# A change to a kernel

A Trainium2 kernel in raw Bass. Each change is traced through the code before it is run; then its result is given, and at the end why.

## The inputs

The reference program's inputs, by name, type and shape:

~~~text
x: float32 [10000, 512]
src: int32 [5000]
dst: int32 [5000]
edge_attr_64: float32 [5000, 64]
L0_gnn_W_e: float32 [64, 512]
L0_gnn_b_e: float32 [512]
L0_gnn_W1: float32 [512, 1024]
L0_gnn_b1: float32 [1024]
L0_gnn_g1: float32 [1024]
L0_gnn_beta1: float32 [1024]
L0_gnn_W2: float32 [1024, 512]
L0_gnn_b2: float32 [512]
L0_gnn_g2: float32 [512]
L0_gnn_beta2: float32 [512]
L0_gnn_eps: float32 []
L0_ffn_controller: float32 [512, 16, 4]
L0_ffn_f1: float32 [512, 16, 4, 32]
L0_ffn_f2: float32 [16, 4, 32, 512]
~~~

## The kernel

This version passes the check below. Parts that the changes do not touch are left out, as marked.

~~~python
import numpy as np
import concourse.bass as bass
from concourse import mybir
from contextlib import ExitStack
F32 = mybir.dt.float32
F32R = mybir.dt.float32r
I32 = mybir.dt.int32
ALU = mybir.AluOpType
ACT = mybir.ActivationFunctionType
AX = mybir.AxisListType
N, H = 10000, 512
E, ED = 5000, 64
P = 128
KH = H // P
F = 2 * H
KF = F // P
EPS = 1e-5
# ... lines 18 to 24 stand in the diff
CW = 500
NCH = N // CW
SUB = 4
RT = CW // SUB
GT = 16
NE, NS, FF = 16, 4, 32
ES = NE * NS
GB = P // GT
TB = 8
BW = TB * P
NB = -(-N // BW)
NT = -(-N // P)
TL = NT - (NB - 1) * TB
F2P = 4
QB = ES // GT
GH = GB // 2
SLOTS = 12
HP = P // 2
XB = 2
def wait_apart(eng, met, *waits):
    found = [(sem, value if isinstance(value, int) else eng.to_reg(value)) for sem, value in waits]
    eng.wait_ge(*met)
    for sem, value in found:
        eng.wait_ge(sem, value)
def edge_aggregate(nc, sem, psum, ident, x, src, dst, edge_attr, W_e, b_e, agg, W1, w1, vectors, vec, w2, first):
    with ExitStack() as ctx:
        def sb(name, shape, dt=F32):
            return ctx.enter_context(nc.sbuf_tensor(name, shape, dt))
        zeros = first["at"][0][:, :, :].rearrange("p j h -> p (j h)")
        web = sb("web", [ED + 1, H])
        before = sb("before", [P, EW * EP])
        trash, mhalf = sb("trash", [P, EW]), sb("mhalf_e", [P, EW])
        scol, dcol = sb("scol", [P, ET], I32), sb("dcol", [P, ET], I32)
        ea = sb("ea", [EP, ET, ED])
        dcolf, cnt = sb("dcolf", [P, ET]), sb("cnt", [P, ET])
# ... lines 60 to 70 stand in the diff
        wld, const = sem("edge_w_loaded"), sem("edge_const")
        zeroed = [sem(f"zeroed{i}") for i in range(ZQ)]
        vld, w1ld, w1h, w1l = sem("vectors_loaded"), sem("w1_loaded"), sem("w1_hi_done"), sem("w1_lo_done")
# ... lines 74 to 92 stand in the diff
                sp.wait_ge(const, 2)
                sp.dma_start(scol[0:EP, :], src.rearrange("(p i) -> p i", i=ET)).then_inc(lds, 16)
                sp.dma_start(dcol[0:EP, :], dst.rearrange("(p i) -> p i", i=ET)).then_inc(ldd, 16)
                attr = edge_attr.rearrange("(p i) d -> p i d", i=ET)
                for p0, p1 in ((0, EP // 16 * 16), (EP // 16 * 16, EP)):
                    sp.dma_start(ea[p0:p1, :, :], attr[p0:p1]).then_inc(lde, 16)
                sp.dma_start(web[0:ED, :], W_e).then_inc(wld, 16)
                sp.dma_start(web[ED:ED + 1, :], b_e.rearrange("(a n) -> a n", a=1)).then_inc(wld, 16)
                sp.wait_ge(zr, 1)
                for i, (c0, c1) in enumerate(pieces):
                    if i >= ZQ:
                        sp.wait_ge(zeroed[i % ZQ], 16 * (i // ZQ))
# ... lines 105 to 125 stand in the diff
                    act.wait_ge(tpr, w + 1)
# ... lines 127 to 141 stand in the diff
                    for t in window(w):
                        act.wait_ge(cpr, t + 1)
# ... lines 144 to 156 stand in the diff
                nc.gpsimd.iota(dcol[:, :].rearrange("p (w i) -> p w i", i=EW), pattern=[[0, EN], [P, EW]], base=N,
# ... lines 158 to 164 stand in the diff
                nc.gpsimd.memset(mhalf[:, :], -0.5).then_inc(const, 1)
                pool.wait_ge(const, 6)
                nc.gpsimd.memset(eaT[ED:ED + 1, :, :], 1.0).then_inc(const, 1)
# ... lines 168 to 181 stand in the diff
                    nc.gpsimd.tensor_tensor(rs[0:EP, a:b], ve[0:EP, a:b], mhalf[0:EP, :], ALU.pow).then_inc(rst, 1)
                def scatter(w):
                    pool.wait_ge(ix, w + 1)
                    if w >= 1:
                        pool.wait_ge(sca, 16 * EW * w)
                    for t in window(w):
                        pool.wait_ge(cbr, t + 1)
                        nc.gpsimd.indirect_dma_start(
# ... lines 190 to 207 stand in the diff
                                                ALU.pow).then_inc(first["rst"], 1)
            @block.vector
            def _(dve):
                nc.vector.memset(zeros[:, :], 0.0).then_inc(zr, 1)
                nc.vector.memset(comb[:, :, :], 0.0).then_inc(zr, 1)
                dve.wait_ge(ldd, 16)
                dve.wait_ge(const, CONST)
                nc.vector.tensor_copy(dcolf[:, :], dcol[:, :]).then_inc(dcf, 1)
                dve.wait_ge(dcf, 1)
                dve.wait_ge(zr, 2)
                def matches(w):
                    a, b = w * EW, (w + 1) * EW
                    dve.wait_ge(drp, w + 1)
                    if w >= 3:
# ... lines 222 to 280 stand in the diff
                dve.wait_ge(vld, 16 * len(vec))
                nc.vector.tensor_scalar_add(first["ope"][:, :], vec["eps"][:, :], 1.0).then_inc(first["opr"], 1)
                dve.wait_ge(first["opr"], 1)
                chunk_normalize(nc, dve, first, 0, 0)
            @block.tensor
            def _(pe):
                def turn(w):
                    if w >= 1:
                        pe.wait_ge(etr, w)
                    for t in window(w):
                        j = t % EW
                        last = nc.tensor.transpose(tp[0:ED, j * EP:(j + 1) * EP], ea[:, t, :], ident[0:EP, 0:EP])
                    last.then_inc(tpr, 1)
                def spread(w):
                    if w >= 1:
                        pe.wait_ge(sl, EW * w)
                    for t in window(w):
                        j = t % EW
                        last = nc.tensor.transpose(drow[0:EP, j * EP:(j + 1) * EP], dcolf[0:EP, t:t + 1].to_broadcast([EP, EP]),
                                                   ident[0:EP, 0:EP])
                    last.then_inc(drp, 1)
                def embed(w):
                    pe.wait_ge(etr, w + 1)
                    for t in window(w):
                        j = t % EW
                        if t >= EW:
                            pe.wait_ge(prr, t - EW + 1)
# ... lines 308 to 313 stand in the diff
                        if t >= 2:
                            pe.wait_ge(cbr, t - 1)
                        for i in range(j, EW):
                            s = (w % 2) * EW + i
                            pick = sel[w % 3][i][0:EP, j * EP:(j + 1) * EP]
                            nc.tensor.matmul(cps[t % 2][0:EP, :], pick, mhi[0:EP, s, :], start=(i == j), stop=False)
                            last = nc.tensor.matmul(cps[t % 2][0:EP, :], pick, mlo[0:EP, s, :], start=False,
                                                    stop=(i == EW - 1))
                        last.then_inc(cpr, 1)
                pe.wait_ge(dcf, 1)
                spread(0)
                pe.wait_ge(lde, 32)
                turn(0)
                pe.wait_ge(wld, 32)
                pe.wait_ge(const, CONST)
                spread(1)
                embed(0)
                for w in range(EN):
                    if w + 2 < EN:
                        spread(w + 2)
                    if w + 1 < EN:
# ... lines 335 to 340 stand in the diff
    for j in range(SUB):
        nc.vector.bn_stats(st[0:RT, j, :], xt[b][0:RT, j, :]).then_inc(first["bst"], 1)
    for j in range(SUB):
        wait_apart(dve, (first["ldx"][b], 32), (first["bst"], c * SUB + j + 1))
        nc.vector.bn_aggr(mv[0:RT, j, :], st[0:RT, j, :]).then_inc(first["bag"], 1)
    dve.wait_ge(first["bag"], c * SUB + SUB)
    nc.vector.tensor_scalar_add(ve[0:RT, :], mv[0:RT, :, 1], EPS).then_inc(first["vpe"], 1)
def chunk_normalize(nc, dve, first, c, b):
    xt, ht, mv, rs, rse = first["xt"], first["ht"], first["mv"], first["rs"], first["rse"]
    dve.wait_ge(first["rst"], c + 1)
    nc.vector.tensor_scalar(rse[0:RT, :], rs[0:RT, :], first["ope"][0:RT, 0:1], None, ALU.mult).then_inc(first["rsd"], 1)
    dve.wait_ge(first["rsd"], c + 1)
    if not (isinstance(c, int) and c < 1):
        dve.wait_ge(first["tpr"], c * KH)
    for j in range(SUB):
        nc.vector.tensor_scalar(ht[0:RT, j, :], xt[b][0:RT, j, :], mv[0:RT, j, 0:1], rse[0:RT, j:j + 1],
                                ALU.subtract, ALU.mult).then_inc(first["nrm"], 1)
def split_weight(dve, whole, hi, lo, hi_done, lo_done, k):
    nc_v = dve
    nc_v.tensor_copy(hi[:, k, :], whole[:, k, :]).then_inc(hi_done, 1)
    dve.wait_ge(hi_done, k + 1)
    nc_v.tensor_tensor(lo[:, k, :], whole[:, k, :], hi[:, k, :].bitcast(F32), ALU.subtract).then_inc(lo_done, 1)
# ... lines 363 to 371 left out
def gnn_up(nc, sem, psum, ident, mhalf, x, agg, w1, vec, h1T, stats1, W2, w2, first, norm):
    with ExitStack() as ctx:
        def sb(name, shape, dt=F32):
            return ctx.enter_context(nc.sbuf_tensor(name, shape, dt))
        whi, wlo = w1["hi"], w1["lo"]
        b1c = vec["b1"]
        xt, ht, ve, rs = first["xt"], first["ht"], first["ve"], first["rs"]
        at = first["at"]
        scratch = sb("table_scratch", [P, 1])
        hhi = [sb(f"hhi{i}", [P, KH, CW], F32R) for i in range(2)]
        hlo = [sb(f"hlo{i}", [P, KH, CW], F32R) for i in range(2)]
        h1o = [sb(f"h1o{i}", [P, KF, CW]) for i in range(2)]
        tb, mb = psum[0:KH], psum[4:8]
        w2ld, w2h, w2l = sem("w2_loaded"), sem("w2_hi_done"), sem("w2_lo_done")
        ldx = first["ldx"]
# ... lines 387 to 389 left out
        vpe, rst, nrm, tpr = first["vpe"], first["rst"], first["nrm"], first["tpr"]
# ... lines 391 to 393 left out
        def span(c):
            return bass.ds(c * CW, CW)
        def chunks(eng, body):
            body(1, 1)
            body(2, 0)
            with eng.Fori(1, (NCH - 2) // 2) as it:
# ... lines 400 to 404 left out
        with nc.Block() as block:
            @block.sync
            def _(sp):
                def load(c, b):
                    if not static(c, 2):
                        sp.wait_ge(hrd, (c - 1) * SUB)
                    for table, to, done in ((x, xt, ldx), (agg, at, lda)):
                        rows = table[span(c), :].rearrange("(j p) h -> p j h", p=RT)
                        for p0, p1 in ((0, RT // 16 * 16), (RT // 16 * 16, RT)):
                            sp.dma_start(to[b][p0:p1, :, :], rows[p0:p1]).then_inc(done[b], 16)
# ... lines 415 to 418 left out
                sp.dma_start(w2["whole"][:, :, :], W2.rearrange("(k p) n -> p k n", p=P)).then_inc(w2ld, 16)
# ... lines 420 to 437 left out
            def _(pool):
                def root(c, b):
                    pool.wait_ge(vpe, c + 1)
                    nc.gpsimd.tensor_tensor(rs[0:RT, :], ve[0:RT, :], mhalf[0:RT, 0:SUB], ALU.pow).then_inc(rst, 1)
                def body(c, b):
                    root(c, b)
                    if isinstance(c, int) and c <= 2:
                        half = range((c - 1) * KF // 2, c * KF // 2)
                        pool.wait_ge(w2ld, 16)
                        for k in half:
                            nc.gpsimd.tensor_copy(w2["hi"][:, k, :], w2["whole"][:, k, :]).then_inc(w2h, 1)
                        for k in half:
                            pool.wait_ge(w2h, k + 1)
                            nc.gpsimd.tensor_tensor(w2["lo"][:, k, :], w2["whole"][:, k, :],
                                                    w2["hi"][:, k, :].bitcast(F32), ALU.subtract).then_inc(w2l, 1)
# ... lines 453 to 456 left out
            def _(dve):
                def prepare(c, b):
                    if not static(c, 1):
                        chunk_statistics(nc, dve, first, c, b)
                        chunk_normalize(nc, dve, first, c, b)
                        dve.wait_ge(lda[b], c * 16 if b == 0 else (c - b) * 16 + 32)
                    for j in range(SUB):
                        if static(c, 1):
                            dve.wait_ge(first["ldj"][j], 32)
                        dve.wait_ge(nrm, c * SUB + j + 1)
                        nc.vector.tensor_tensor(ht[0:RT, j, :], ht[0:RT, j, :], at[b][0:RT, j, :], ALU.add).then_inc(hrd, 1)
                def low(c, b):
                    if not static(c, 2):
                        dve.wait_ge(mmr, (c - 1) * KF)
                    for k in range(KH):
                        dve.wait_ge(hir, c * KH + k + 1)
                        nc.vector.tensor_tensor(hlo[b][:, k, :], tb[k][:, 0:CW], hhi[b][:, k, :].bitcast(F32),
                                                ALU.subtract).then_inc(lor, 1)
                def stats(c, b, m0, m1):
                    for m in range(m0, m1):
                        dve.wait_ge(evr, c * KF + m + 1)
                        nc.vector.bn_stats(stats1[:, m, bass.ds(c * 6, 6)], h1o[b][:, m, :]).then_inc(str_, 1)
# ... lines 479 to 492 left out
            def _(act):
                def high(c, b):
                    if not static(c, 2):
                        act.wait_ge(mmr, (c - 1) * KF)
                    for k in range(KH):
                        act.wait_ge(tpr, c * KH + k + 1)
                        nc.scalar.activation(hhi[b][:, k, :], tb[k][:, 0:CW], ACT.Copy).then_inc(hir, 1)
                def evict(c, b, m0, m1):
# ... lines 501 to 506 left out
                    for m in range(m0, m1):
                        act.wait_ge(mmr, c * KF + m + 1)
                        nc.scalar.activation(h1o[b][:, m, :], mb[m % 4][:, 0:CW], ACT.Identity,
                                             bias=b1c[:, m:m + 1]).then_inc(evr, 1)
# ... lines 511 to 520 left out
            def _(pe):
                def turn(c, b):
                    if static(c, 1):
                        for j in range(SUB):
                            pe.wait_ge(hrd, j + 1)
                            for k in range(KH):
                                last = nc.tensor.transpose(tb[k][:, j * RT:(j + 1) * RT],
                                                           ht[0:RT, j, k * P:(k + 1) * P], ident[0:RT, 0:RT])
                                if j == SUB - 1:
                                    last.then_inc(tpr, 1)
                        return
                    pe.wait_ge(hrd, (c + 1) * SUB)
                    pe.wait_ge(lor, c * KH)
                    for k in range(KH):
                        for j in range(SUB):
                            last = nc.tensor.transpose(tb[k][:, j * RT:(j + 1) * RT], ht[0:RT, j, k * P:(k + 1) * P],
                                                       ident[0:RT, 0:RT])
                        last.then_inc(tpr, 1)
                def multiply(c, b, m0, m1):
                    if m0 == 0 and static(c, 1):
                        product_by_chunk(nc, [mb[m][:, 0:CW] for m in range(m0, m1)], whi, wlo, hhi[b], hlo[b], KH,
                                         lambda k: pe.wait_ge(lor, k + 1), mmr)
                        return
                    if m0 == 0:
                        pe.wait_ge(lor, (c + 1) * KH)
                    for m in range(m0, m1):
# ... lines 547 to 553 stand in the diff
                    turn(c, b)
                    multiply(c - 1, 1 - b, 4, KF)
                chunks(pe, body)
                multiply(NCH - 1, 1, 0, KF)
def keep_clock(nc, bank, ident, n):
    for _ in range(n):
        nc.tensor.matmul(bank[:, 0:P], ident[:, :], ident[:, :], start=True, stop=True)
def product_by_chunk(nc, outs, w_hi, w_lo, a_hi, a_lo, chunks, ready, done):
    for k in range(chunks):
        ready(k)
        for m, out in enumerate(outs):
            cols = slice(m * P, (m + 1) * P)
            nc.tensor.matmul(out, w_hi[:, k, cols], a_hi[:, k, :], start=(k == 0), stop=False)
            nc.tensor.matmul(out, w_hi[:, k, cols], a_lo[:, k, :], start=False, stop=False)
            last = nc.tensor.matmul(out, w_lo[:, k, cols], a_hi[:, k, :], start=False, stop=(k == chunks - 1))
# ... lines 569 to 572 left out
def norm_root(nc, pool, norm, mhalf):
    pool.wait_ge(norm["vpe"], 1)
    nc.gpsimd.tensor_tensor(norm["rs"][:, :], norm["ve"][:, :], mhalf[:, 0:norm["n"]], ALU.pow).then_inc(norm["rst"], 1)
def norm_finish(nc, dve, norm, gam, bet, n):
    mv, ve, rs, sc, sh = norm["mv"], norm["ve"], norm["rs"], norm["sc"], norm["sh"]
# ... lines 578 to 580 left out
    nc.vector.tensor_tensor(sc[:, :], gam[:, :], rs[:, :], ALU.mult).then_inc(norm["scr"], 1)
    dve.wait_ge(norm["scr"], 1)
    nc.vector.tensor_tensor(rs[:, :], mv[:, :, 0], sc[:, :], ALU.mult).then_inc(norm["tmr"], 1)
    dve.wait_ge(norm["tmr"], 1)
    nc.vector.tensor_tensor(sh[:, :], bet[:, :], rs[:, :], ALU.subtract).then_inc(norm["shr"], 1)
    dve.wait_ge(norm["shr"], 1)
def gnn_down(nc, sem, psum, ident, mhalf, h1T, vec, w2, h2T, stats2, norm, norm2, f1, f1s, wf1, h2first, ldh2):
    with ExitStack() as ctx:
        def sb(name, shape, dt=F32):
            return ctx.enter_context(nc.sbuf_tensor(name, shape, dt))
        whi, wlo = w2["hi"], w2["lo"]
        b2c, sc, sh = vec["b2"], norm["sc"], norm["sh"]
        h1 = [sb(f"h1in{i}", [P, KF, CW]) for i in range(2)]
        aw = sb("a_whole", [P, KF, CW])
        ahi = [sb(f"ahi{i}", [P, KF, CW], F32R) for i in range(2)]
        alo = [sb(f"alo{i}", [P, KF, CW], F32R) for i in range(2)]
        h2o = [sb(f"h2o{i}", [P, KH, CW]) for i in range(2)]
# ... lines 598 to 604 left out
        def span(c):
            return bass.ds(c * CW, CW)
        def static(c, least):
            return isinstance(c, int) and c < least
        def chunks(eng, body):
            body(0, 0)
            body(1, 1)
            with eng.Fori(1, NCH // 2) as it:
# ... lines 613 to 616 left out
        with nc.Block() as block:
# ... lines 618 to 650 left out
            def _(dve):
                def low(c, b):
                    if not static(c, 2):
                        dve.wait_ge(mmr, (c - 1) * KH)
                    for k in range(KF):
                        dve.wait_ge(hir, c * KF + k + 1)
                        nc.vector.tensor_tensor(alo[b][:, k, :], aw[:, k, :], ahi[b][:, k, :].bitcast(F32),
                                                ALU.subtract).then_inc(lor, 1)
                def stats(c, b, m0=0, m1=KH):
                    for m in range(m0, m1):
                        dve.wait_ge(evr, c * KH + m + 1)
                        nc.vector.bn_stats(stats2[:, m, bass.ds(c * 6, 6)], h2o[b][:, m, :]).then_inc(str_, 1)
# ... lines 663 to 676 left out
            def _(act):
                act.wait_ge(norm["shr"], 1)
                def nonlinear(c, b):
# ... lines 680 to 683 left out
                    for k in range(KF):
# ... lines 685 to 688 left out
                        nc.scalar.activation(aw[:, k, :], h1[b][:, k, :], ACT.Silu, bias=sh[:, k:k + 1],
                                             scale=sc[:, k:k + 1]).then_inc(awr, 1)
                        act.wait_ge(awr, c * KF + k + 1)
                        nc.scalar.activation(ahi[b][:, k, :], aw[:, k, :], ACT.Copy).then_inc(hir, 1)
                def evict(c, b):
# ... lines 694 to 696 left out
                    for m in range(KH):
                        act.wait_ge(mmr, c * KH + m + 1)
                        nc.scalar.activation(h2o[b][:, m, :], psum[(4 * b + m)][:, 0:CW], ACT.Identity,
                                             bias=b2c[:, m:m + 1]).then_inc(evr, 1)
# ... lines 701 to 710 left out
            def _(pe):
                def multiply(c, b):
                    if static(c, 1):
                        keep_clock(nc, psum[7], ident, 20)
                        product_by_chunk(nc, [psum[m][:, 0:CW] for m in range(KH)], whi, wlo, ahi[b], alo[b], KF,
# ... lines 716 to 718 left out
                    for m in range(KH):
                        if not static(c, 2):
                            pe.wait_ge(evr, (c - 2) * KH + m + 1)
                        product(nc, psum[4 * b + m][:, 0:CW], whi, wlo, ahi[b], alo[b], KF, m).then_inc(mmr, 1)
                chunks(pe, multiply)
def mixture(nc, sem, psum, ident, mhalf, x, h2T, x1d, seld, controller, f1s, f2, out, stats2, norm2, wf1, h2first, ldh):
    with ExitStack() as ctx:
        def sb(name, shape, dt=F32):
            return ctx.enter_context(nc.sbuf_tensor(name, shape, dt))
        f2s = sb("f2s", [P, NE, H])
# ... lines 729 to 734 left out
        x1 = [sb(f"x1_{i}", [P, H]) for i in range(XB)]
        st, mv = sb("st2", [P, 6]), sb("mvx", [P, 2])
        ve, rs = sb("vex", [P, 1]), sb("rsx", [P, 1])
        xn = [sb(f"xn2_{i}", [P, H]) for i in range(2)]
        xhi = [sb(f"xn2_hi{i}", [P, H], F32R) for i in range(2)]
        xlo = [sb(f"xn2_lo{i}", [P, H], F32R) for i in range(2)]
# ... lines 741 to 747 left out
        ihi = [sb(f"inter_hi{i}", [P, H], F32R) for i in range(QB)]
        ilo = [sb(f"inter_lo{i}", [P, H], F32R) for i in range(QB)]
        x1b = [sb(f"x1_back{i}", [P, H]) for i in range(2)]
# ... lines 751 to 768 left out
        bst, bag, vpe, rst = sem("x1_stats"), sem("x1_meanvar"), sem("x1_var_eps"), sem("x1_rstd")
# ... lines 770 to 784 left out
        def row(k, j):
            if k * TB + j >= (NB - 1) * TB:
                j += (k - (NB - 1)) * TB
                return N - TL * P + j * P
# ... lines 789 to 791 left out
        def blocks(eng, body):
# ... lines 793 to 811 left out
        def schedule(front, back):
# ... lines 813 to 835 left out
            for m in range(max(tiles(front), tiles(back))):
# ... lines 837 to 844 left out
                if behind:
                    yield "rows", m
# ... lines 847 to 963 left out
        with nc.Block() as block:
            @block.sync
            def _(sp):
# ... lines 967 to 969 left out
                def load_h(k, p):
# ... lines 971 to 974 left out
                    sp.dma_start(h2[p % 2][:, :, 0:width], h2T[:, :, bass.ds(row(k, 2 * p), width)].rearrange("m p n -> p m n"))\
                        .then_inc(ldh[p % 2], 16)
                def load_x(k, j):
# ... lines 978 to 980 left out
                    sp.dma_start(x1[t % XB][:, :], x[bass.ds(row(k, j), P), :]).then_inc(ldx[t % XB], 16)
                def store_x1(k, j):
                    t = k * TB + j
                    sp.wait_ge(x1r, t + 1)
                    sp.dma_start(x1d[bass.ds(t * P, P), :], x1[t % XB][:, :]).then_inc(x1s[t % XB], 16)
                def load_back(kb, j):
# ... lines 987 to 990 left out
                    sp.dma_start(x1b[j % 2][:, :], x1d[bass.ds(t * P, P), :]).then_inc(ldb[j % 2], 16)
                def store_selection(k, p):
# ... lines 993 to 999 left out
                    slot = q % (SLOTS // 2) * 2 * ES * GB * P
                    sp.dma_start(bass.AP(seld.tensor, slot, [[GB * P, n], [P + GT, GB], [1, GT]]),
# ... lines 1002 to 1009 left out
                def store_out(kb, j):
                    t = kb * TB + j
                    sp.wait_ge(otr, t + 1)
                    sp.dma_start(out[bass.ds(row(kb, j), P), :], x1b[j % 2][:, :]).then_inc(ots[j % 2], 16)
# ... lines 1014 to 1048 left out
            def _(pool):
# ... lines 1050 to 1053 left out
                def root(k, j):
                    t = k * TB + j
                    pool.wait_ge(vpe, t + 1)
                    nc.gpsimd.tensor_tensor(rs[:, :], ve[:, :], mhalf[:, 0:1], ALU.pow).then_inc(rst, 1)
                def split(k, j):
# ... lines 1059 to 1063 left out
                    nc.gpsimd.tensor_tensor(xlo[j % 2][:, :], xn[j % 2][:, :], xhi[j % 2][:, :].bitcast(F32),
                                            ALU.subtract).then_inc(xlr, 1)
                def body(k, kb):
                    for what, n in schedule(k, kb):
                        if what == "stats":
                            root(k, n)
# ... lines 1070 to 1076 left out
            def _(dve):
                def constants():
# ... lines 1079 to 1081 left out
                    nc.vector.tensor_copy(eye[:, :], ident[:, :]).then_inc(cstv, 1)
# ... lines 1083 to 1088 left out
                    nc.vector.tensor_scalar(mtg[:, :], gid[:, 0:GH], pqf[:, 0:1], None, ALU.is_equal).then_inc(cstv, 1)
                def new_tile(k, j):
# ... lines 1091 to 1093 left out
                    nc.vector.tensor_tensor(x1[t % XB][:, :], x1[t % XB][:, :], bA[:, :], ALU.add).then_inc(x1r, 1)
                def statistics(k, j):
                    t = k * TB + j
                    dve.wait_ge(x1r, t + 1)
                    nc.vector.bn_stats(st[:, :], x1[t % XB][:, :]).then_inc(bst, 1)
                    dve.wait_ge(bst, t + 1)
                    nc.vector.bn_aggr(mv[:, :], st[:, :]).then_inc(bag, 1)
                    dve.wait_ge(bag, t + 1)
                    nc.vector.tensor_scalar_add(ve[:, :], mv[:, 1:2], EPS).then_inc(vpe, 1)
                def normalize(k, j):
                    t = k * TB + j
                    dve.wait_ge(rst, t + 1)
                    if not static(t, 2):
                        dve.wait_ge(t2, t - 1)
                        dve.wait_ge(xlr, t - 1)
                    nc.vector.tensor_scalar(xn[t % 2][:, :], x1[t % XB][:, :], mv[:, 0:1], rs[:, 0:1],
                                            ALU.subtract, ALU.mult).then_inc(xnr, 1)
                def select(k, p):
# ... lines 1112 to 1116 left out
                    nc.vector.tensor_tensor(lg3, bL[0:n, :].rearrange("p (g t) -> p g t", t=GT),
                                            tie[0:n, :].unsqueeze(1).to_broadcast([n, GB, GT]), ALU.add).then_inc(lgr, 1)
# ... lines 1119 to 1124 left out
                    nc.vector.tensor_tensor(pn[q % 2][0:n, :].rearrange("p (g t) -> p g t", t=GT), lg3,
                                            mx[0:n, :].unsqueeze(2).to_broadcast([n, GB, GT]), ALU.is_equal).then_inc(pnr, 1)
                def spread(k, p):
# ... lines 1128 to 1131 left out
                    nc.vector.tensor_tensor(pbd[:, 0:n, :, :].rearrange("p a e g -> p (a e) g"),
                                            bP[:, 0:n * ES].unsqueeze(2).to_broadcast([P, n * ES, GH]),
                                            mtg[:, :].unsqueeze(1).to_broadcast([P, n * ES, GH]), ALU.mult).then_inc(pbr, 1)
# ... lines 1135 to 1140 left out
                def inter_low(kb, u):
# ... lines 1142 to 1145 left out
                    nc.vector.tensor_tensor(ilo[b][:, :], bI[b][:, :], ihi[b][:, :].bitcast(F32),
                                            ALU.subtract).then_inc(ilr, 1)
                def result(kb, j):
# ... lines 1149 to 1151 left out
                    nc.vector.tensor_tensor(x1b[j % 2][:, :], bF[:, :], x1b[j % 2][:, :], ALU.add).then_inc(otr, 1)
# ... lines 1153 to 1185 left out
            def _(act):
                act.wait_ge(norm2["shr"], 1)
                def nonlinear(k, p, c0, c1):
# ... lines 1189 to 1191 left out
                    for c in range(c0, c1):
                        nc.scalar.activation(h2[p % 2][:, c, 0:width], h2[p % 2][:, c, 0:width], ACT.Silu, bias=sh[:, c:c + 1],
                                             scale=sc[:, c:c + 1]).then_inc(gr, 1)
                def to_yT(k, kb, j, c, r):
                    t = k * TB + j
                    act.wait_ge(yp, t * KH + c + r + 1)
                    nc.scalar.activation(yT[:, c:c + 2, :, j * GB + r * GH:j * GB + (r + 1) * GH],
                                         bank_pairs(kb, j)[c // 2][r][:, :].rearrange("p (c e g) -> p c e g", c=2, g=GH), ACT.Copy).then_inc(yr, 1)
                def body(k, kb):
                    for what, n in schedule(k, kb):
# ... lines 1202 to 1210 left out
                        if what == "unit":
# ... lines 1212 to 1215 left out
                            nc.scalar.activation(ihi[b][:, :], bI[b][:, :], ACT.Copy).then_inc(ihr, 1)
                        if what == "turn_x":
# ... lines 1218 to 1221 left out
                            nc.scalar.activation(xT[:, n % 2, :, :], bB[:, :].rearrange("p (k n) -> p k n", n=P),
                                                 ACT.Copy).then_inc(xTr, 1)
                        if what == "inner":
# ... lines 1225 to 1227 left out
                            for s in range(1, NS, 2):
                                relu(nc.scalar.activation, n[1], s, ACT.Relu).then_inc(ina, 1)
                blocks(act, body)
            @block.tensor
            def _(pe):
# ... lines 1233 to 1266 left out
                def sums(k, kb, j):
# ... lines 1268 to 1275 left out
                    for h, pair in enumerate(bank_pairs(kb, j)):
# ... lines 1277 to 1281 left out
                        for c in (2 * h, 2 * h + 1):
                            for part in (xhi, xlo):
                                for r in range(2):
                                    rows = slice(r * HP, (r + 1) * HP)
# ... lines 1286 to 1367 left out
def gnn_mixture(nc, x, src, dst, edge_attr, W_e, b_e, W1, b1, g1, beta1, W2, b2, g2, beta2, eps,
                controller, f1, f2, out):
    agg = nc.dram_tensor("aggregate", [N + TRASH, H], F32, kind="Internal").ap()
# ... lines 1371 to 1374 left out
    with ExitStack() as ctx:
        psum = [ctx.enter_context(nc.psum_tensor(f"bank{i}", [P, 512], F32)) for i in range(8)]
        ident = ctx.enter_context(nc.sbuf_tensor("ident", [P, P], F32))
        mhalf = ctx.enter_context(nc.sbuf_tensor("mhalf", [P, KF], F32))
        stats2 = ctx.enter_context(nc.sbuf_tensor("stats2", [P, KH, NCH * 6], F32))
        def sem(name):
            return ctx.enter_context(nc.semaphore(name))
# ... lines 1382 to 1385 left out
        with nc.Block() as block:
            @block.gpsimd
            def _(pool):
                nc.gpsimd.memset(ident[:, :], 0.0).then_inc(identity, 1)
# ... lines 1390 to 1398 left out
        def split_buffers(ctx, name, chunks, width):
            return {part: ctx.enter_context(nc.sbuf_tensor(f"{name}_{part}", [P, chunks, width], F32R))
                    for part in ("hi", "lo")}
        def norm_buffers(ctx, name, n):
# ... lines 1403 to 1406 left out
            part["scr"], part["tmr"], part["shr"] = sem(f"{name}_scale"), sem(f"{name}_mean_scaled"), sem(f"{name}_shift")
            return part
        def first_buffers(ctx, wide):
            def sb(name, shape):
                return ctx.enter_context(nc.sbuf_tensor(name, shape, F32))
            xt0, ht, xt1, at1 = [wide[:, i, :].rearrange("p (j h) -> p j h", j=SUB) for i in range(4)]
            part = {"xt": [xt0, xt1], "at": [sb("at0", [P, SUB, H]), at1], "ht": ht,
                    "comb": wide[:, 2:4, :].rearrange("p a (t h) -> p (a t) h", h=H), "st": sb("st", [P, SUB, 6]), "mv": sb("mv", [P, SUB, 2]),
                    "ope": sb("one_plus_eps", [P, 1])}
# ... lines 1416 to 1418 left out
            part["ldj"] = [sem(f"agg_first_loaded{j}") for j in range(SUB)]
            part["bst"], part["bag"], part["vpe"] = sem("xstats"), sem("xmeanvar"), sem("xvar_eps")
# ... lines 1421 to 1428 left out
        with nc.sbuf_tensor("stats1", [P, KF, NCH * 6], F32) as stats1, ExitStack() as second:
            norm1 = norm_buffers(second, "norm1", KF)
            w2 = split_buffers(second, "w2", KF, H)
            with ExitStack() as first:
                w1 = split_buffers(first, "w1", KH, F)
                whole = first.enter_context(nc.sbuf_tensor("weight_whole", [P, KH * F], F32))
# ... lines 1435 to 1437 left out
                edge_aggregate(nc, sem, psum, ident, x, src, dst, edge_attr, W_e, b_e, agg, W1, w1, vectors, vec, w2, chunk)
                gnn_up(nc, sem, psum, ident, mhalf, x, agg, w1, vec, h1T, stats1, W2, w2, chunk, norm1)
            gnn_down(nc, sem, psum, ident, mhalf, h1T, vec, w2, h2T, stats2, norm1, norm2, f1, f1s, wf1, h2first, ldh)
        mixture(nc, sem, psum, ident, mhalf, x, h2T, x1d, seld, controller, f1s, f2, out, stats2, norm2, wf1, h2first, ldh)
# ... lines 1442 to 1459 left out
~~~

## The check

Each version is built for the chip and then run in the instruction-level simulator with its race detector on. The run must end, and the outputs must be finite and agree with the reference within bounds. A version can fail by a data race, a semaphore race, a deadlock, NaN or inf, wrong values, a read of memory that it has not written, or a refusal by the build. The simulator fills memory that was never written with NaN and refuses most reads of bytes that still belong to an earlier tile.

## Change 1, to the kernel above

~~~diff
--- before.py
+++ after.py
@@ -18,7 +18,9 @@
 EP, ET = 125, 40
 EW = 4
 EN = ET // EW
-XW = 4
+XW = 6
+GW = 3
+IDLE = 16
 ZQ = 3
 ZC = 2048
 TRASH = EW * P
@@ -60,11 +62,11 @@
         away, gone = sb("away", [P, ET]), sb("gone", [P, ET])
         idx = sb("idx", [P, ET], I32)
         eaT = sb("eaT", [ED + 1, 2, EW * EP])
-        xg = sb("xg", [P, XW * EW, H])
+        xg = sb("xg", [P, (XW - 2) * EW, H])
+        groups = [xg[:, w * EW:(w + 1) * EW, :] for w in range(XW - 2)] + [first["xt"][0], first["ht"]]
         st, mv = sb("est", [P, ET, 6]), sb("emv", [P, ET, 2])
         ve, rs, nb = sb("eve", [P, ET]), sb("ers", [P, ET]), sb("enb", [P, ET])
         sel = [[sb(f"sel{i}_{j}", [P, (j + 1) * EP], F32R) for j in range(EW)] for i in range(3)]
-        scr = [sb(f"scr{j}", [P, (j + 1) * EP]) for j in range(EW)]
         comb = first["comb"]
         mhi, mlo = w2["hi"], w2["lo"]
         tp, drow, emb, cps = psum[0], psum[1], psum[2:6], psum[6:8]
@@ -74,19 +76,25 @@
         lds, ldd, lde = sem("src_loaded"), sem("dst_loaded"), sem("attr_loaded")
         gat = [sem(f"rows_gathered{i}") for i in range(XW)]
         sca = sem("rows_added")
-        zr, dcf, drp, sl, ct = sem("zeros_ready"), sem("dstf"), sem("dst_row_psum"), sem("sel_ready"), sem("cnt_ready")
+        zr, dcf, drp, sl = sem("zeros_ready"), sem("dstf"), sem("dst_row_psum"), sem("sel_ready")
         aw, gn, ix = sem("away_ready"), sem("gone_ready"), sem("idx_ready")
+        nmr = sem("normalized")
         bst, bag, vpe, rst, nbr = sem("estats"), sem("emeanvar"), sem("evar_eps"), sem("erstd"), sem("emean_rstd")
-        prr, msr, mhr, mlr = sem("pre_ready"), sem("msg_ready"), sem("msg_hi_ready"), sem("msg_lo_ready")
+        prr, mhr, mlr = sem("pre_ready"), sem("msg_hi_ready"), sem("msg_lo_ready")
         tpr, etr, emr, cpr, cbr = sem("ea_transposed"), sem("eaT_ready"), sem("emb_ready"), sem("comb_psum"), sem("comb_ready")
         CONST = 8
-        flat = agg.rearrange("a b -> (a b)").rearrange("(p c) -> p c", p=P)
+        flat = agg[0:N, :].rearrange("a b -> (a b)").rearrange("(p c) -> p c", p=P)
         cols = flat.shape[1]
         pieces = [(c, min(c + ZC, cols)) for c in range(0, cols, ZC)]
         def window(w):
             return range(w * EW, (w + 1) * EW)
-        def slot(t):
-            return t % (XW * EW)
+        def rows_of(t):
+            return groups[t // EW % XW][:, t % EW, :]
+        def load_sums(eng, start):
+            rows = agg[0:CW, :].rearrange("(j p) h -> p j h", p=RT)
+            for j in range(start, SUB, 2):
+                for p0, p1 in ((0, RT // 16 * 16), (RT // 16 * 16, RT)):
+                    eng.dma_start(first["at"][0][p0:p1, j, :], rows[p0:p1, j, :]).then_inc(first["ldj"][j], 16)
         with nc.Block() as block:
             @block.sync
             def _(sp):
@@ -105,21 +113,22 @@
                     sp.dma_start(flat[:, c0:c1], zeros[:, 0:c1 - c0]).then_inc(zeroed[i % ZQ], 16)
                 for i in range(ZQ):
                     sp.wait_ge(zeroed[i], 16 * len(pieces[i::ZQ]))
-                sp.dma_start(w1["whole"][:, :, :], W1.rearrange("(k p) n -> p k n", p=P)).then_inc(w1ld, 16)
                 with nc.allow_non_contiguous_dma(reason="vectors by channel"):
                     for name in ("b1", "g1", "beta1", "b2", "g2", "beta2"):
                         sp.dma_start(vec[name][:, :], vectors[name].rearrange("(m p) -> p m", p=P)).then_inc(vld, 16)
                 sp.dma_start(vec["eps"][:, :], vectors["eps"].rearrange("(a n) -> a n", a=1).to_broadcast([P, 1]))\
                     .then_inc(vld, 16)
                 rows = x[0:CW, :].rearrange("(j p) h -> p j h", p=RT)
+                sp.wait_ge(sca, 16 * EW * 3)
+                sp.wait_ge(mlr, EW * (XW - 1))
                 for p0, p1 in ((0, RT // 16 * 16), (RT // 16 * 16, RT)):
                     sp.dma_start(first["xt"][0][p0:p1, :, :], rows[p0:p1]).then_inc(first["ldx"][0], 16)
+                for k in range(KH):
+                    sp.wait_ge(sca, 16 * EW * (k + 4))
+                    sp.dma_start(w1["whole"][:, k, :], W1[k * P:(k + 1) * P, :]).then_inc(w1ld, 16)
                 sp.wait_ge(vld, 16 * len(vec))
                 sp.wait_ge(sca, 16 * ET)
-                rows = agg[0:CW, :].rearrange("(j p) h -> p j h", p=RT)
-                for j in range(SUB):
-                    for p0, p1 in ((0, RT // 16 * 16), (RT // 16 * 16, RT)):
-                        sp.dma_start(first["at"][0][p0:p1, j, :], rows[p0:p1, j, :]).then_inc(first["ldj"][j], 16)
+                load_sums(sp, 0)
             @block.scalar
             def _(act):
                 def attributes(w):
@@ -127,15 +136,17 @@
                     if w >= 2:
                         act.wait_ge(emr, EW * (w - 1))
                     nc.scalar.activation(eaT[0:ED, w % 2, :], tp[0:ED, 0:EW * EP], ACT.Copy).then_inc(etr, 1)
+                def normalize(w):
+                    act.wait_ge(nbr, w + 1)
+                    for t in window(w):
+                        nc.scalar.activation(rows_of(t)[0:EP, :], rows_of(t)[0:EP, :], ACT.Identity, bias=nb[0:EP, t:t + 1],
+                                             scale=rs[0:EP, t:t + 1]).then_inc(nmr, 1)
                 def messages(w):
                     for t in window(w):
-                        s = slot(t)
                         act.wait_ge(prr, t + 1)
-                        nc.scalar.activation(xg[0:EP, s, :], xg[0:EP, s, :], ACT.Relu, bias=nb[0:EP, t:t + 1]).then_inc(msr, 1)
-                        act.wait_ge(msr, t + 1)
                         if w >= 2:
                             act.wait_ge(cpr, EW * (w - 1))
-                        nc.scalar.activation(mhi[0:EP, t % (2 * EW), :], xg[0:EP, s, :], ACT.Copy).then_inc(mhr, 1)
+                        nc.scalar.activation(mhi[0:EP, t % (2 * EW), :], rows_of(t)[0:EP, :], ACT.Relu).then_inc(mhr, 1)
                 def collect(w):
                     if w >= 2:
                         act.wait_ge(sca, 16 * EW * (w - 1))
@@ -144,13 +155,23 @@
                         nc.scalar.activation(comb[0:EP, t % (2 * EW), :], cps[t % 2][0:EP, :], ACT.Copy).then_inc(cbr, 1)
                 act.wait_ge(const, CONST)
                 attributes(0)
+                normalize(0)
                 for w in range(EN):
-                    if w >= 1:
+                    late = w >= EN - 2
+                    if w >= 1 and not late:
                         collect(w - 1)
-                    if w + 1 < EN:
+                    if w + 1 < EN and not late:
                         attributes(w + 1)
                     messages(w)
+                    if late:
+                        collect(w - 1)
+                    if w + 1 < EN and late:
+                        attributes(w + 1)
+                    if w + 1 < EN:
+                        normalize(w + 1)
                 collect(EN - 1)
+                act.wait_ge(sca, 16 * ET)
+                load_sums(nc.scalar, 1)
             @block.gpsimd
             def _(pool):
                 nc.gpsimd.memset(scol[:, :], 0).then_inc(const, 1)
@@ -158,7 +179,7 @@
                                channel_multiplier=1).then_inc(const, 1)
                 nc.gpsimd.memset(before[:, :], 1.0).then_inc(const, 1)
                 pool.wait_ge(const, 3)
-                nc.gpsimd.affine_select(out=before[:, :], in_=before[:, :], compare_op=ALU.is_gt, fill=0.0,
+                nc.gpsimd.affine_select(out=before[:, :], in_=before[:, :], compare_op=ALU.is_ge, fill=0.0,
                                         base=(EW - 1) * EP, pattern=[[-1, EW * EP]], channel_multiplier=1).then_inc(const, 1)
                 nc.gpsimd.iota(trash[:, :], pattern=[[P, EW]], base=N, channel_multiplier=1,
                                allow_small_or_imprecise_dtypes=True).then_inc(const, 1)
@@ -168,14 +189,14 @@
                 pool.wait_ge(const, 7)
                 nc.gpsimd.memset(cnt[:, :], 0.0).then_inc(const, 1)
                 pool.wait_ge(const, CONST)
-                def gather(w):
+                def gather(t):
+                    w = t // EW
                     if w >= XW:
                         pool.wait_ge(mhr, EW * (w - XW + 1))
                         pool.wait_ge(mlr, EW * (w - XW + 1))
-                    for t in window(w):
-                        nc.gpsimd.indirect_dma_start(
-                            out=xg[:, slot(t), :], out_offset=None, in_=x, in_offset=bass.IndirectOffsetOnAxis(
-                                ap=scol[:, t:t + 1], axis=0)).then_inc(gat[w % XW], 16)
+                    nc.gpsimd.indirect_dma_start(
+                        out=rows_of(t), out_offset=None, in_=x, in_offset=bass.IndirectOffsetOnAxis(
+                            ap=scol[:, t:t + 1], axis=0)).then_inc(gat[w % XW], 16)
                 def root(w):
                     a, b = w * EW, (w + 1) * EW
                     pool.wait_ge(vpe, w + 1)
@@ -190,18 +211,18 @@
                             out=agg, out_offset=bass.IndirectOffsetOnAxis(ap=idx[:, t:t + 1], axis=0),
                             in_=comb[:, t % (2 * EW), :], in_offset=None, compute_op=ALU.add).then_inc(sca, 16)
                 pool.wait_ge(lds, 16)
-                for w in range(XW):
-                    gather(w)
-                for w in range(XW - 1):
+                for t in range(XW * EW):
+                    gather(t)
+                for w in range(4):
                     root(w)
                 for i in range(ZQ):
                     pool.wait_ge(zeroed[i], 16 * len(pieces[i::ZQ]))
                 for w in range(EN):
                     scatter(w)
-                    if w + XW < EN:
-                        gather(w + XW)
-                    if w + XW - 1 < EN:
-                        root(w + XW - 1)
+                    for t in range(XW * EW + GW * w, min(XW * EW + GW * (w + 1), ET)):
+                        gather(t)
+                    if w >= 1 and w + 3 < EN:
+                        root(w + 3)
                     if w == EN - 2:
                         pool.wait_ge(first["vpe"], 1)
                         nc.gpsimd.tensor_tensor(first["rs"][0:RT, :], first["ve"][0:RT, :], mhalf[0:RT, 0:SUB],
@@ -222,59 +243,61 @@
                         dve.wait_ge(cpr, EW * (w - 2))
                     for t in window(w):
                         i = t % EW
-                        nc.vector.tensor_scalar(sel[w % 3][i][0:EP, :], drow[0:EP, 0:(i + 1) * EP],
-                                                dcolf[0:EP, t:t + 1], None, ALU.is_equal).then_inc(sl, 1)
+                        nc.vector.scalar_tensor_tensor(
+                            out=sel[w % 3][i][0:EP, :], in0=drow[0:EP, 0:(i + 1) * EP], scalar=dcolf[0:EP, t:t + 1],
+                            in1=before[0:EP, (EW - 1 - i) * EP:EW * EP], op0=ALU.is_equal, op1=ALU.mult,
+                            accum_out=cnt[0:EP, t:t + 1]).then_inc(sl, 1)
                     nc.vector.tensor_tensor(away[:, a:b], trash[:, :], dcolf[:, a:b], ALU.subtract).then_inc(aw, 1)
-                    for t in window(w):
-                        i = t % EW
-                        dve.wait_ge(sl, t + 1)
-                        nc.vector.tensor_tensor_reduce(out=scr[i][0:EP, :], in0=sel[w % 3][i][0:EP, :].bitcast(F32),
-                                                       in1=before[0:EP, (EW - 1 - i) * EP:EW * EP], scale=1.0, scalar=0.0,
-                                                       op0=ALU.mult, op1=ALU.max, accum_out=cnt[0:EP, t:t + 1]).then_inc(ct, 1)
                     dve.wait_ge(aw, w + 1)
-                    dve.wait_ge(ct, b)
-                    nc.vector.tensor_tensor(gone[:, a:b], away[:, a:b], cnt[:, a:b], ALU.mult).then_inc(gn, 1)
+                    dve.wait_ge(sl, b)
+                    nc.vector.scalar_tensor_tensor(out=gone[:, a:b], in0=cnt[:, a:b], scalar=1.5, in1=away[:, a:b],
+                                                   op0=ALU.is_gt, op1=ALU.mult).then_inc(gn, 1)
                     dve.wait_ge(gn, w + 1)
                     nc.vector.tensor_tensor(idx[:, a:b], gone[:, a:b], dcolf[:, a:b], ALU.add).then_inc(ix, 1)
                 def statistics(w):
                     a, b = w * EW, (w + 1) * EW
                     dve.wait_ge(gat[w % XW], 16 * EW * (w // XW + 1))
                     for t in window(w):
-                        nc.vector.bn_stats(st[0:EP, t, :], xg[0:EP, slot(t), :]).then_inc(bst, 1)
+                        nc.vector.bn_stats(st[0:EP, t, :], rows_of(t)[0:EP, :]).then_inc(bst, 1)
                     for t in window(w):
                         dve.wait_ge(bst, t + 1)
                         nc.vector.bn_aggr(mv[0:EP, t, :], st[0:EP, t, :]).then_inc(bag, 1)
                     dve.wait_ge(bag, b)
                     nc.vector.tensor_scalar_add(ve[0:EP, a:b], mv[0:EP, a:b, 1], EPS).then_inc(vpe, 1)
-                def combine(w):
+                def bias(w):
                     a, b = w * EW, (w + 1) * EW
                     dve.wait_ge(rst, w + 1)
                     nc.vector.scalar_tensor_tensor(out=nb[0:EP, a:b], in0=mv[0:EP, a:b, 0], scalar=-1.0, in1=rs[0:EP, a:b],
                                                    op0=ALU.mult, op1=ALU.mult).then_inc(nbr, 1)
-                    dve.wait_ge(nbr, w + 1)
+                def combine(w):
                     for t in window(w):
                         dve.wait_ge(emr, t + 1)
-                        nc.vector.scalar_tensor_tensor(out=xg[0:EP, slot(t), :], in0=xg[0:EP, slot(t), :],
-                                                       scalar=rs[0:EP, t:t + 1], in1=emb[t % EW][0:EP, :],
-                                                       op0=ALU.mult, op1=ALU.add).then_inc(prr, 1)
+                        dve.wait_ge(nmr, t + 1)
+                        nc.vector.tensor_tensor(rows_of(t)[0:EP, :], rows_of(t)[0:EP, :], emb[t % EW][0:EP, :], ALU.add)\
+                            .then_inc(prr, 1)
                     if w >= 2:
                         dve.wait_ge(cpr, EW * (w - 1))
                     for t in window(w):
                         dve.wait_ge(mhr, t + 1)
-                        nc.vector.tensor_tensor(mlo[0:EP, t % (2 * EW), :], xg[0:EP, slot(t), :],
-                                                mhi[0:EP, t % (2 * EW), :].bitcast(F32), ALU.subtract).then_inc(mlr, 1)
+                        nc.vector.scalar_tensor_tensor(out=mlo[0:EP, t % (2 * EW), :], in0=rows_of(t)[0:EP, :], scalar=0.0,
+                                                       in1=mhi[0:EP, t % (2 * EW), :].bitcast(F32), op0=ALU.max,
+                                                       op1=ALU.subtract).then_inc(mlr, 1)
                 matches(0)
                 matches(1)
                 statistics(0)
+                bias(0)
                 statistics(1)
+                bias(1)
                 for w in range(EN):
                     combine(w)
+                    if 2 <= w + 1 < EN:
+                        bias(w + 1)
                     if w + 2 < EN:
                         statistics(w + 2)
                         matches(w + 2)
                     if w == EN - 2:
                         chunk_statistics(nc, dve, first, 0, 0)
-                dve.wait_ge(w1ld, 16)
+                dve.wait_ge(w1ld, 16 * KH)
                 for k in range(KH):
                     split_weight(nc.vector, w1["whole"], w1["hi"], w1["lo"], w1h, w1l, k)
                 dve.wait_ge(w1l, KH)
@@ -308,6 +331,9 @@
                         nc.tensor.matmul(emb[t % EW][0:EP, :], eaT[:, w % 2, j * EP:(j + 1) * EP], web[:, :],
                                          start=True, stop=True).then_inc(emr, 1)
                 def add_up(w):
+                    if w >= 1:
+                        pe.wait_ge(cbr, w * EW - 1)
+                    keep_clock(nc, cps[0], ident, IDLE)
                     pe.wait_ge(mlr, EW * (w + 1))
                     for t in window(w):
                         j = t % EW
@@ -335,6 +361,9 @@
                         turn(w + 1)
                         embed(w + 1)
                     add_up(w)
+                keep_clock(nc, tp, ident, 40)
+                pe.wait_ge(sca, 16 * (ET - EW + 1))
+                keep_clock(nc, tp, ident, 24)
 def chunk_statistics(nc, dve, first, c, b):
     xt, st, mv, ve = first["xt"], first["st"], first["mv"], first["ve"]
     dve.wait_ge(first["ldx"][b], (c - b) * 16 + 32)
@@ -547,7 +576,6 @@
                         if not (static(c, 1) and m < 4):
                             pe.wait_ge(evr, c * KF + m - 3)
                         product(nc, mb[m % 4][:, 0:CW], whi, wlo, hhi[b], hlo[b], KH, m).then_inc(mmr, 1)
-                keep_clock(nc, mb[3], ident, 16)
                 turn(0, 0)
                 def body(c, b):
                     multiply(c - 1, 1 - b, 0, 4)
~~~

### Trace

1. Hunks in order.
 - Constants: XW 4→6, GW=3, IDLE=16.
 - Buffers: `xg` holds XW-2=4 groups; `xt[0]` and `ht` become groups 4 and 5; `scr` goes.
 - Semaphores: `ct` and `msr` go, `nmr` and two `gat` come. `flat` covers `agg[0:N]` only. `load_sums` is new.
 - SP: later `xt[0]` load, W1 in four DMAs, half of the sums.
 - ACT: `normalize`, Relu straight into `mhi`, late reordering, the other half of the sums.
 - Pool: `is_ge` mask, gathers three per window, roots moved.
 - DVE: fused match and count, `bias`, add, max/subtract.
 - PE: `keep_clock` on `cps[0]` and `tp`, a wait on `sca`; in `gnn_up` one `keep_clock` goes.

2. Group sharing. Window w uses group w%6, so group 4 serves only window 4 and group 5 only window 5 (EN=10). The load into `xt[0]` waits `mlr` for EW*(XW-1)=20, which is the end of window 4's last DVE read; each such read waited `mhr`, so ACT's read is over too. `ht` is first rewritten by `chunk_normalize`, on DVE after `combine(9)`. `zeros` lies in `at0`, a separate tensor, and `comb` in `wide[:, 2:4]`. No overlap is visible.

3. Gather counts. The first 24 tiles go out at once. Loop trip 0 issues t=24..26, trip 1 27..29, trip 4 36..38, trip 5 t=39. For t=24, w=6, the waits are `mhr`≥4 and `mlr`≥4, so window 0 is consumed. `gat[0]` then receives four more, and DVE waits 16*4*2=128: the whole total. `statistics(9)` runs in DVE trip 7 and needs t=39 from Pool trip 5. These waits close.

4. Is the fused match still right? The mask value is (EW-1)*EP + p - col; with col=(EW-1-i)*EP+q this is i*EP+p-q≥0, so each edge counts itself and earlier matches. A first occurrence has count 1, any other at least 2; `is_gt` 1.5 separates them if the accumulator adds. Masked `sel` keeps matches with q≤own index, and a first occurrence has only such matches, so its sum is complete. Rows of later occurrences go to trash. Operands: one PSUM input `drow`, one SBUF input, one pointer scalar; the PSUM rule of one tensor input holds. `sl` still gates `spread`, and `dve.wait_ge(sl, b)` covers `cnt`.

5. Normalizing. ACT writes rows*rs+nb after `nbr`, which follows rst, vpe and the statistics that read the rows. DVE adds `emb` after `nmr` and `emr`; ACT's Relu waits `prr`; `mlo` takes max(rows,0)-mhi after `mhr`. The algebra equals the former version, and the dropped `msr` intermediate no longer exists.

6. Deadlock? `root(3)` before `scatter(0)` needs `statistics(3)`, DVE trip 1, after `combine(1)`; that needs `normalize(1)` (ACT trip 0) and `messages(1)` (after `collect(0)`, which for w<2 needs no `sca`). Middle: Pool trip 3 `root(6)` needs DVE trip 4's statistics; `bias(6)` uses it in trip 5. Last: `root(9)` in Pool trip 6 feeds `bias(9)` in DVE trip 8. At ACT trip 8, `messages(8)` needs `embed(8)`, issued in PE trip 7; `collect(7)` needs `add_up(7)`, also trip 7; then `attributes(9)` frees `embed(9)` in PE trip 8. No cycle.

7. PE fillers. `add_up(w)` waits `cbr`≥4w-1, so tile 4w-2, the last even user of `cps[0]`, is collected before the dummy matmuls write that bank. At w=9, 35 covers t=34. For `tp`, `embed(9)` waited `etr`≥10, so ACT's last read is over. No bank conflict.

8. Loads. W1 slice k waits `sca` 16*4*(k+4): 256, 320, 384, 448. `scatter(w)` waits 64w before issuing, so each value is a complete window. DVE waits 16*KH=64 on `w1ld`, the full total. `load_sums` on both queues waits 640=16*ET, with one `ldj` semaphore per j and two DMAs adding to 32. Closed.

9. Trash rows. `flat` now stops at row N, so `agg[N:]` receives no zeros. `scatter` uses `compute_op=ALU.add` and sends rows 125..127 and repeats there. The DMA skill page states that an accumulating DMA reads its destination. Is that harmful? No printed reader takes rows ≥N: sums read 0..CW and later chunks stay below N. Thus no output is corrupted, but unwritten bytes are read by the accumulate and NaN stays in those rows. Whether the check observes such an accumulate is not shown; the suspicion remains open.

10. The final PE wait: `pe.wait_ge(sca, 16 * (ET - EW + 1))` = 16*37=592. `scatter(9)` first waits `sca`≥576, then issues four DMAs, t=36..39, each after only its own `cbr`, all with `.then_inc(sca, 16)`. Nothing waits between them. Which increment takes the value to 592? The Trainium skill's DMA page states that nothing orders DMAs across the 16 engines, and that with two DMAs sharing one semaphore a wait can be met by the later one's increments. So any of the four, or parts of several, can meet 592. Every other printed wait on `sca` is at a window total (64w or 640). The matmuls that follow only touch `tp`, so no data depends on it, but the semaphore condition itself is ambiguous.

11. Weighing. Slots, banks, algebra and progress close. Two places stay open: the unwritten trash rows, met from the first scatter but unread afterwards, and the partial-window wait of 592, which fits the description of a wait that different increments can meet and does not depend on values. The second is the firmer fault under a race detector; whether increments from one Pool queue count as ordered leaves room for a pass. The forecast is a semaphore race at that PE wait.

Verdict before the run: it fails with a semaphore race (chance of passing: 42 in 100).

### Result

The version failed with a semaphore race.

~~~text
SemaphoreRace: PE (I-2004) waits for semaphore $148 rows_added >= 592, which can be met by Pool (I-776) (incremented it to 528), Pool (I-780) (incremented it to 544), Pool (I-784) (incremented it to 560), Pool (I-788) (incremented it to 576), Pool (I-796) (incremented it to 592) and also by Pool (I-776) (incremented it to 528), Pool (I-780) (incremented it to 544), Pool (I-784) (incremented it to 560), Pool (I-788) (incremented it to 576), Pool (I-808) (incremented it to 640): on hardware the wait may pass after either.
~~~

## Trying a fix

Step 10 found it. The message's 592 is 16 * (ET - EW + 1): Pool I-796 (incremented to 592) or I-808 (to 640) can supply the one counted increment beyond 576. The wait needs a window total; 576 keeps the fillers before the last scatter's completion.

~~~diff
--- before.py
+++ after.py
@@ -363,5 +363,5 @@
                     add_up(w)
                 keep_clock(nc, tp, ident, 40)
-                pe.wait_ge(sca, 16 * (ET - EW + 1))
+                pe.wait_ge(sca, 16 * (ET - EW))
                 keep_clock(nc, tp, ident, 24)
 def chunk_statistics(nc, dve, first, c, b):
~~~

At 576 the wait counts exactly the 36 scatters of windows 0 to 8. `scatter(9)` issues its four only after Pool's own wait for 576, so the uncounted increments come after all counted ones. The fillers still write only `tp`, on the engine that uses that bank next, and no new wait cycle arises. The remaining risk is a fault hidden by the first one, chiefly the accumulates into the trash rows that `flat` no longer zeroes. Chance of passing: 83 in 100.

The patched version passed the check.

The pass bears out the semaphore race as the fault and closes the forecast's doubt about the trash rows as far as the check goes; the patched version was not run on a chip. The patch cures the fault by fixing which increments the wait counts. It gives up the wait for sixteen counts from window 9. "576 keeps the fillers before the last scatter's completion" is too strong: it lets them start earlier, but nothing holds the last scatter back until they end.

## Why change 1 failed

The rule is the message's: different increments must not be able to meet one wait. An increment that a wait does not count is safe when it is ordered after the wait or after the increments counted. Before the change PE had no printed wait on `sca`, and the printed waits of the other engines on it stood at window totals, where `scatter` itself waits before it issues more. On a chip, what follows the wait is `keep_clock(nc, tp, ident, 24)`, which reads only `ident` and no scattered row, so an early pass disturbs timing alone; only the checker objects.

The trace in hindsight. The forecast was right, and step 10 decided it. Its clause "Every other printed wait on `sca` is at a window total" holds: SP's 192 and 256 to 448, `scatter`'s 64w, `collect`'s 64(w-1), and 640. Step 9's doubt about the unzeroed trash rows closes as far as the check goes: the patched version keeps `flat = agg[0:N, :]` and passed. Step 4 left open whether `accum_out` adds; the pass supports it.

To carry over. When a wait is added on a semaphore that several DMAs raise, check that every increment it does not count is ordered after the wait, or after the increments it counts, for instance because the issuing queue waits for that value before issuing more. A value inside a group of DMAs that nothing orders in this way can be met by different ones, even if only filler work follows.
